# Start-up schedule of the five engines before the first group: two-batch statistics lead, early first-layer products, second PSUM bank for the first means, a separate Vector order for the first top-k pass

A Trainium2 kernel in raw Bass, reviewed for correctness before it was run.

## The reference

~~~python
import numpy as np
import jax
import jax.numpy as jnp
def _softmax(x, axis=-1):
    return jax.nn.softmax(x, axis=axis)
def _gelu(x):
    return jax.nn.gelu(x, approximate=True)
def _silu(x):
    return jax.nn.silu(x)
def _sigmoid(x):
    return jax.nn.sigmoid(x)
def _layernorm(x, axis=-1, eps=1e-05):
    m = jnp.mean(x, axis=axis, keepdims=True)
    v = jnp.var(x, axis=axis, keepdims=True)
    return (x - m) / jnp.sqrt(v + eps)
def _scatter_add(tgt, idx, src, axis=0):
    return tgt.at[idx].add(src)
def _segment_sum(src, seg, n):
    return jax.ops.segment_sum(src, seg, n)
kernel_name = 'mk_adj_preln_d1_adj_r2_b8da49'
def setup_inputs(seed: int=0):
    np.random.seed(seed)
    _w = jnp.asarray
    def _rec_inputs():
        import jax
        import jax.numpy as jnp
        _gk = jax.random.key(seed)
        x = 7.22e-05 + 1 * jax.random.normal(jax.random.fold_in(_gk, 1), (32, 256, 1024), jnp.float32)
        _w = (1.0 + jnp.arange(256, dtype=jnp.float32)) ** (-0.5)
        _w = _w / _w.mean()
        _pij = jnp.clip(0.0078125 * _w[:, None] * _w[None, :], 0.0, 1.0)
        _a = jax.random.uniform(jax.random.fold_in(_gk, 2), (256, 256)) < _pij
        _a = jnp.logical_or(_a, jnp.swapaxes(_a, -1, -2))
        _a = jnp.logical_or(_a, jnp.eye(256, dtype=bool))
        _af = _a.astype(jnp.float32)
        _af = _af * jax.random.uniform(jax.random.fold_in(_gk, 3), (256, 256), jnp.float32, 0.05, 0.0885215)
        adj = _af
        return (x, adj)
    x, adj = _rec_inputs()
    def _L0_gnn_setup():
        import jax, jax.numpy as jnp
        import numpy as np
        B, S, N = (8, 256, 1024)
        HID = 256
        K = 8
        def _construct_adj(x, k):
            Bn, Sn, Nn = x.shape
            fv = x.mean(axis=1)
            nf = fv / jnp.linalg.norm(fv, axis=1, keepdims=True)
            sim = nf[:, :, None] * nf[:, None, :]
            kk = min(k, Nn - 1)
            _, idx = jax.lax.top_k(sim, kk + 1)
            idx = idx[..., 1:]
            b_ix = jnp.arange(Bn)[:, None, None]
            r_ix = jnp.arange(Nn)[None, :, None]
            adj = jnp.zeros((Bn, Nn, Nn), x.dtype).at[b_ix, r_ix, idx].set(1.0)
            adj = jnp.maximum(adj, jnp.swapaxes(adj, 1, 2))
            d = jnp.arange(Nn)
            adj = adj.at[:, d, d].set(1.0)
            return adj
        def _gc(x, adj, W, b):
            deg = adj.sum(axis=2, keepdims=True)
            deg = jnp.where(deg == 0, jnp.ones_like(deg), deg)
            h = x @ W.T + b
            return jnp.einsum('bij,bjh->bih', adj / deg, h)
        key = jax.random.key(seed)
        k0, k1, k2 = jax.random.split(key, 3)
        x = jax.random.normal(k0, (B, S, N), jnp.float32)
        W1 = jax.random.normal(k1, (HID, S), jnp.float32) * 0.02
        b1 = jnp.zeros((HID,), jnp.float32)
        W2 = jax.random.normal(k2, (S, HID), jnp.float32) * 0.02
        b2 = jnp.zeros((S,), jnp.float32)
        return {'x': x, 'W1': W1, 'b1': b1, 'W2': W2, 'b2': b2}
    _L0_gnn_all = _L0_gnn_setup()
    _L0_gnn_in = {k: v for k, v in _L0_gnn_all.items() if k in ('b1', 'b2')}
    del _L0_gnn_all
    return {'x': x, 'adj': adj, 'L0_gnn_b1': _L0_gnn_in['b1'], 'L0_gnn_b2': _L0_gnn_in['b2']}
def reference(x, adj, L0_gnn_b1, L0_gnn_b2):
    import jax
    import jax.numpy as jnp
    def _L0_gnn_ref(x, W1, b1, W2, b2):
        import jax, jax.numpy as jnp
        import numpy as np
        B, S, N = (8, 256, 1024)
        HID = 256
        K = 8
        def _construct_adj(x, k):
            Bn, Sn, Nn = x.shape
            fv = x.mean(axis=1)
            nf = fv / jnp.linalg.norm(fv, axis=1, keepdims=True)
            sim = nf[:, :, None] * nf[:, None, :]
            kk = min(k, Nn - 1)
            _, idx = jax.lax.top_k(sim, kk + 1)
            idx = idx[..., 1:]
            b_ix = jnp.arange(Bn)[:, None, None]
            r_ix = jnp.arange(Nn)[None, :, None]
            adj = jnp.zeros((Bn, Nn, Nn), x.dtype).at[b_ix, r_ix, idx].set(1.0)
            adj = jnp.maximum(adj, jnp.swapaxes(adj, 1, 2))
            d = jnp.arange(Nn)
            adj = adj.at[:, d, d].set(1.0)
            return adj
        def _gc(x, adj, W, b):
            deg = adj.sum(axis=2, keepdims=True)
            deg = jnp.where(deg == 0, jnp.ones_like(deg), deg)
            h = x @ W.T + b
            return jnp.einsum('bij,bjh->bih', adj / deg, h)
        adj = _construct_adj(x, K)
        xr = jnp.swapaxes(x, 1, 2)
        h = jax.nn.relu(_gc(xr, adj, W1, b1))
        h = _gc(h, adj, W2, b2)
        return jnp.swapaxes(h, 1, 2)
    h = jnp.maximum(_layernorm(x, axis=-1), 0.0)
    x = x + _L0_gnn_ref(h, adj, L0_gnn_b1, adj, L0_gnn_b2)
    return x
_drawn_inputs = setup_inputs
def setup_inputs(seed=0):
    import zlib
    import numpy as np
    out = dict(_drawn_inputs(seed))
    spreads = {'L0_gnn_b1': (0.0, 0.555), 'L0_gnn_b2': (0.0, 0.1)}
    factors = {}
    for name, (base, spread) in spreads.items():
        noise = np.random.default_rng([zlib.crc32(name.encode()), seed]).standard_normal(out[name].shape)
        drawn = base * np.exp(spread * noise) if base else spread * noise
        out[name] = jnp.asarray(drawn.astype(out[name].dtype))
    for name, factor in factors.items():
        out[name] = (out[name] * factor).astype(out[name].dtype)
    return out
~~~

## The kernel before

This version passed the check below.

Parts that the change does not touch are left out, as marked.

~~~python
import concourse.bass as bass
from concourse import mybir
from concourse.alu_op_type import AluOpType as ALU
from contextlib import ExitStack
ACT = mybir.ActivationFunctionType
AX = mybir.AxisListType
F32 = mybir.dt.float32
F16 = mybir.dt.float16
BF16 = mybir.dt.bfloat16
U32 = mybir.dt.uint32
B, S, N = 32, 256, 1024
P = 128
KC = S // P
HALF = 512
NH = N // HALF
TOPK = 8
NC = 8
NU = TOPK
U0 = 1
DEG = float(TOPK + 1)
EPS = 1e-5
BIG = 2.0 ** 100
PAD = 8
TK = 9
LANES = 32
PARTS = 3
GB = P // LANES
SIZES = (4,) * 8
NG = len(SIZES)
FIRST = [sum(SIZES[:g]) for g in range(NG)]
GROUP = [g for g in range(NG) for _ in range(SIZES[g])]
LANE = [n - FIRST[GROUP[n]] for n in range(B)]
NX, NHL, NHF = 12, 10, 3
RB = 8
RG = 3
HMAX = 32.0
TINY = 2.0 ** -40
ROOM = 2.0 ** 14
CLASS_WANT = (1, -2, 0, -3)
UMARK = 16.0
def node_class_constants():
    import numpy as np
    lanes = np.arange(P)
    cls, part, b = lanes % NC, (lanes % LANES) // NC, lanes // LANES
    live = part < PARTS
    want = np.where(live, np.array(CLASS_WANT)[cls % 4] + UMARK * (cls // 4), 99).astype(np.float32)
    neg1 = np.where(live & (part >= 1), -1, 0)
    neg2 = np.where(live & (part == 2), -1, 0)
    plain = np.where(live & (cls == 0), 1, 0)
    shut = np.where(live & (cls != 0), -BIG, 0)
# ... lines 51 to 59 left out
    for p in range(P):
        if part[p] == 0:
            pick[p, 0, b[p], cls[p]] = 1
            pick[p, 1, b[p], :] = coef[cls[p]]
            isu[p, b[p]] = cls[p] == 4
    base = np.zeros((P, 96), np.float32)
    base[:, 32:64] = np.tile(const, GB)
    return np.concatenate([head, pick.reshape(P, -1), base, isu], 1).astype(np.float32)
C_WANT, C_NEG1, C_NEG2, C_PLAIN, C_SHUT, C_PICK = 0, 1, 2, 3, 4, 5
C_BASE = C_PICK + 64
C_ISU = C_BASE + 96
C_ALL = C_ISU + GB
def gnn_kernel(nc, x, adj_t, bias1, bias1_row, bias2_row, consts, out):
    x_v = x.rearrange("b (k p) n -> b p k n", p=P)
    out_v = out.rearrange("b (k p) n -> b p k n", p=P)
    with ExitStack() as ctx:
        def sb(name, shape, dt=F32):
            return ctx.enter_context(nc.sbuf_tensor(name, shape, dt))
        def sem(name):
            return ctx.enter_context(nc.semaphore(name))
# ... lines 80 to 141 left out
        ps = [ctx.enter_context(nc.psum_tensor(f"ps{i}", [P, KC, HALF], F32)) for i in range(3)]
        pf = ctx.enter_context(nc.psum_tensor("pf", [P, HALF], F32))
        pm = ctx.enter_context(nc.psum_tensor("pm", [P, HALF], F32))
# ... lines 145 to 206 left out
        def batches(g):
            return range(FIRST[g], FIRST[g] + SIZES[g])
        def is_group(g):
            return 0 <= g < NG
        def is_batch(n):
            return 0 <= n < B
        def ends(g):
            if g < 0:
                return 0
            return FIRST[g] + SIZES[g] if g < NG else B
        def front(g, q):
            if g + 1 >= NG:
                return None
            n = max(ends(g + 1) - 1, 0) + q
            stop = max(ends(g + 2) - 1, 0) if g + 2 < NG else B
            return n if n < stop else None
        def unit(g, i):
            of = NH * SIZES[g]
            layer, u = (1, i) if i < of else (2, i - of)
            return layer, FIRST[g] + u // NH, u % NH
        def units(g, q):
            return [unit(g, i) for i in range(q * SIZES[g], (q + 1) * SIZES[g])] if is_group(g) else []
        def place(layer, n, half):
            g = GROUP[n]
            return 2 * NH * FIRST[g] + (layer - 1) * NH * SIZES[g] + NH * LANE[n] + half
        def unit_of_place(i):
            g = max(k for k in range(NG) if 2 * NH * FIRST[k] <= i)
            return unit(g, i - 2 * NH * FIRST[g])
        def hold(dve, s, value, column):
            dve.wait_ge(s, value)
            dve.memset(spare[:, column:column + 1], 0.0)
        block = ctx.enter_context(nc.Block())
        @block.sync
        def _(sp):
            def load(n):
                for k in range(KC):
                    sp.dma_start(xs[:, n % NX, k], x_v[n, :, k]).then_inc(x_in[n % NX][k], 16)
            load(0)
            for dst, src in ((wt[:], adj_t.rearrange("(k p) o -> p k o", p=P)), (cs[:], consts),
                             (b1[:], bias1), (b1r[:], bias1_row.to_broadcast([P, S])),
                             (b2r[:], bias2_row.to_broadcast([P, S]))):
                sp.dma_start(dst, src).then_inc(loaded, 16)
            for n in range(1, NX):
                load(n)
            for n in range(B):
                sp.wait_ge(done, NH * (n + 1))
                sp.dma_start(out_v[n], xs[:, n % NX]).then_inc(stored[n % NX], 16)
                if n >= 1 and n - 1 + NX < B:
                    sp.wait_ge(stored[(n - 1) % NX], 16 * ((n - 1) // NX + 1))
                    load(n - 1 + NX)
            for n in range(B - NX, B):
                sp.wait_ge(stored[n % NX], 16 * (n // NX + 1))
        @block.tensor
        def _(pe):
            pe.wait_ge(const_ready, 5)
            pe.wait_ge(wabs, 1)
            for k in range(KC):
                last = pe.matmul(pm_r, ones[:], wa[:, k], start=(k == 0), stop=(k == KC - 1))
            last.then_inc(wsum, 1)
            def main(layer, n, half):
                slot, cols = n % NHL, slice(half * HALF, (half + 1) * HALF)
                i = place(layer, n, half)
                if i >= 3:
                    was, m, h = unit_of_place(i - 3)
                    pe.wait_ge(lo2_ready if was == 1 else done, NH * m + h + 1)
                if layer == 1:
                    pe.wait_ge(lo_ready, KC * (n + 1))
                else:
                    pe.wait_ge(lo2_ready, NH * n + half + 1)
                    if half == 0:
                        pe.wait_ge(yu_put, n + 1)
                if i == 0:
                    pe.wait_ge(w_ready, 1)
                for m in range(KC):
                    o = slice(m * P, (m + 1) * P)
                    for k in range(KC):
                        for w, part in ((wh, 0), (wh, 1), (wl, 0)):
                            pe.matmul(ps[i % 3][:, m], w[:, k, o], hl[:, slot, part, k, cols],
                                      start=(k == 0 and w is wh and part == 0), stop=False)
            def rows(layer, n, half):
                g, cols = GROUP[n], slice(half * HALF, (half + 1) * HALF)
                i = place(layer, n, half)
                lanes = slice(LANE[n] * LANES, (LANE[n] + 1) * LANES)
                if half == 0 and n == FIRST[g]:
                    pe.wait_ge(l1w_ready if layer == 1 else l2w_ready, g + 1)
                    pe.wait_ge(onehot_ready, g + 1)
                w = (l1w if layer == 1 else l2w)[:, g % 2]
                for m in range(KC):
                    last = pe.matmul(ps[i % 3][:, m], w[lanes, m * P:(m + 1) * P],
                                     onehot[lanes, g % 2, cols], start=False, stop=True)
                last.then_inc(l1_ps if layer == 1 else l2_ps, 1)
            def means(g, half):
                cols = slice(half * HALF, (half + 1) * HALF)
                pe.wait_ge(lo_ready, KC * ends(g))
                if NH * g + half > 0:
                    pe.wait_ge(fv_copied, NH * g + half)
                for k in range(KC):
                    for part in range(2):
                        for n in batches(g):
                            o = slice(LANE[n] * LANES, (LANE[n] + 1) * LANES)
                            last = pe.matmul(pf[o, :], ones_h[:, 0:LANES], hl[:, n % NHL, part, k, cols],
                                             start=(k == 0 and part == 0), stop=(k == KC - 1 and part == 1))
                last.then_inc(fv_ready, 1)
            def class_sizes(g):
                pe.wait_ge(cr_ready, 2 * (g + 1))
                if g > 0:
                    pe.wait_ge(row_x, 2 * g)
                    pe.wait_ge(v1_ready, KC * g)
                pe.matmul(pm_n, ones_h[:], cr[:], start=True, stop=True).then_inc(n_ready, 1)
            def plain_rows(g):
                pe.wait_ge(q1r_ready, g + 1)
                pe.wait_ge(nd_ready, g + 1)
                for k in range(KC):
                    last = pe.matmul(pm_r, q1r[:, k].rearrange("p b c -> p (b c)"), wt[:, k],
                                     start=(k == 0), stop=(k == KC - 1))
                last.then_inc(row_ps, 1)
            def times_q1(g):
                pe.wait_ge(q1_ready, 4 * (g + 1))
                pe.wait_ge(row_x, 2 * g + 1)
                for m in range(KC):
                    for k in range(KC):
                        last = pe.matmul(pm_q[:, m], wt[:, k, m * P:(m + 1) * P], q1[:, k],
                                         start=(k == 0), stop=(k == KC - 1))
                last.then_inc(wq1_ready, 1)
            def times_q2(g):
                pe.wait_ge(q2_ready, KC * (g + 1))
                pe.wait_ge(v1_ready, KC * (g + 1))
                for k in range(KC):
                    last = pe.matmul(pm_r, q2[:, k].rearrange("p b c -> p (b c)"), wt[:, k],
                                     start=(k == 0), stop=(k == KC - 1))
                last.then_inc(row_ps, 1)
            for g in range(-2, NG):
                for i, u in enumerate(units(g, 0)):
                    main(*u)
                    rows(*u)
                    if i == 0:
                        times_q1(g)
                if is_group(g + 1):
                    means(g + 1, 0)
                if not is_group(g) and is_group(g + 1):
                    means(g + 1, 1)
                for i, u in enumerate(units(g, 1)):
                    main(*u)
                    rows(*u)
                    if i == 0 and is_group(g + 1):
                        means(g + 1, 1)
                third = units(g, 2)
                for u in third[:2]:
                    main(*u)
                if is_group(g):
                    times_q2(g)
                for u in third[2:3]:
                    main(*u)
                for u in third[:3]:
                    rows(*u)
                for u in third[3:]:
                    main(*u)
                    rows(*u)
                fourth = units(g, 3)
                for u in fourth[:1]:
                    main(*u)
                    rows(*u)
                if is_group(g + 1):
                    class_sizes(g + 1)
                for u in fourth[1:-1]:
                    main(*u)
                    rows(*u)
                if is_group(g + 1):
                    plain_rows(g + 1)
                for u in fourth[1:][-1:]:
                    main(*u)
                    rows(*u)
        @block.scalar
        def _(act):
            act.wait_ge(const_ready, 5)
            act.activation(spare[:, 6:7], eps[:], ACT.Sqrt)
            act.wait_ge(loaded, 16 * 5)
            act.activation(wa[:], wt[:], ACT.Abs).then_inc(wabs, 1)
            def prepare():
                act.wait_ge(scale_ready, 1)
                act.activation(wh[:], wt[:], ACT.Copy, scale=scal(S_)).then_inc(w_hi, 1)
            def root(n):
                if not is_batch(n):
                    return
                act.wait_ge(mv_done, KC * (n + 1))
                act.activation(std[:, n % RB], mv[:, n % RB, :, 1], ACT.Sqrt, bias=eps[:]
                               ).then_inc(std_ready, 1)
            def h_chunk(n, k):
                c = KC * n + k
                if k == 0:
                    act.wait_ge(coef_ready, n + 1)
                if c >= NHF:
                    act.wait_ge(lo_ready, c - NHF + 1)
                act.activation(hf[:, c % NHF], xs[:, n % NX, k], ACT.Relu, bias=nbias[:, n % RB, k:k + 1],
                               scale=rstd[:, n % RB, k:k + 1],
                               accum_out=s_all[:, GROUP[n] % RG, LANE[n], k:k + 1]).then_inc(h_ready, 1)
            def h_hi(n, k):
                c = KC * n + k
                act.wait_ge(h_ready, c + 1)
                if n >= NHL:
                    act.wait_ge(l2_ps, NH * (n - NHL + 1))
                act.activation(hl[:, n % NHL, 0, k], hf[:, c % NHF], ACT.Copy).then_inc(hi_ready, 1)
            def means_copy(g, half):
                act.wait_ge(fv_ready, NH * g + half + 1)
                if half == 0 and g > 0:
                    act.wait_ge(topk, TK * g)
                act.activation(fv[:, half * HALF:(half + 1) * HALF], pf[:], ACT.Copy).then_inc(fv_copied, 1)
            def y_hi(n, half):
                i, g = place(1, n, half), GROUP[n]
                act.wait_ge(l1_ps, NH * n + half + 1)
                for m in range(KC):
                    last = act.activation(hl[:, n % NHL, 0, m, half * HALF:(half + 1) * HALF], ps[i % 3][:, m],
                                          ACT.Relu, accum_out=acc[:, g % 2, half, m, LANE[n]:LANE[n] + 1])
                last.then_inc(hi2_ready, 1)
            def class_values(g):
                act.wait_ge(wq1_ready, g + 1)
                if g > 1:
                    act.wait_ge(q2_ready, KC * (g - 1))
                for m in range(KC):
                    act.activation(v1[:, g % 2, m], pm_q[:, m], ACT.Relu, bias=b1[:, m:m + 1]
                                   ).then_inc(v1_ready, 1)
            def split_rows(r):
                act.wait_ge(row_x, r + 1)
                act.activation(ra[:], rx[:], ACT.Copy).then_inc(row_a, 1)
                act.wait_ge(row_t, r + 1)
                act.activation(rb[:], rt[:], ACT.Copy).then_inc(row_b, 1)
            def make_h(n, k):
                if n is not None:
                    h_chunk(n, k)
                    h_hi(n, k)
            for g in range(-2, NG):
                for q in range(4):
                    n = front(g, q)
                    us = units(g, q) if q < 2 else []
                    if q == 0 and g == -2:
                        root(0)
                    make_h(n, 0)
                    if q == 1 and is_group(g + 1):
                        means_copy(g + 1, 0)
                    for u in us[0:1]:
                        y_hi(*u[1:])
                    if q == 0 and is_group(g):
                        class_values(g)
                    make_h(n, 1)
                    for u in us[1:2]:
                        y_hi(*u[1:])
                    if n is not None:
                        root(n + 1)
                    for u in us[2:3]:
                        y_hi(*u[1:])
                    if q == 1 and is_group(g + 1):
                        means_copy(g + 1, 1)
                    for u in us[3:]:
                        y_hi(*u[1:])
                    if g == -2 and q == 1:
                        prepare()
                    if q == 2 and is_group(g):
                        split_rows(2 * g + 1)
                    if q == 3 and is_group(g + 1):
                        split_rows(2 * (g + 1))
        @block.gpsimd
        def _(pool):
            pool.memset(eps[:], EPS).then_inc(const_ready, 1)
            pool.memset(ones[:], 1.0).then_inc(const_ready, 1)
            pool.memset(q1r[:], 0.0).then_inc(const_ready, 1)
            pool.memset(q2[:], 0.0).then_inc(const_ready, 1)
            pool.memset(ones_h[:], 1.0).then_inc(const_ready, 1)
            NEWTON = 6
            def coefs(n):
                if not is_batch(n):
                    return
                base, s = NEWTON * n, n % RB
                var, mean, r = mv[:, s, :, 1], mv[:, s, :, 0], r0[:, s]
                pool.wait_ge(r0_ready, n + 1)
                pool.tensor_tensor(nw[:, 0], r, r, ALU.mult).then_inc(newton, 1)
                pool.tensor_scalar(nw[:, 1], var, EPS, 1.0, ALU.add, ALU.mult).then_inc(newton, 1)
                pool.tensor_scalar(nw[:, 4], mean, -1.0, 0.0, ALU.mult, ALU.add).then_inc(newton, 1)
                pool.wait_ge(newton, base + 2)
                pool.tensor_tensor(nw[:, 2], nw[:, 0], nw[:, 1], ALU.mult).then_inc(newton, 1)
# ... lines 486 to 491 left out
            def gather(n):
                g, j, slot = GROUP[n], LANE[n], n % NHL
                if n == FIRST[g]:
                    pool.wait_ge(idx_ready, g + 1)
# ... lines 496 to 498 left out
                with ExitStack() as regs:
                    at = [regs.enter_context(pool.register(f"at{n}_{t}")) for t in range(TOPK)]
                    pool.reg_load(at, idx[j * LANES:j * LANES + 1, 0:TOPK])
                    for t in range(TOPK):
                        v = pool.snap(at[t], min_val=0, max_val=N - 1)
                        pool.tensor_copy(gat[:, j, t], hl[:, slot, :, :, bass.ds(v, 1)].rearrange(
                            "p a k o -> p a (k o)")).then_inc(gathered, 1)
                pool.tensor_tensor(hu[:, j], hl[:, slot, 0, :, U0:U0 + NU], hl[:, slot, 1, :, U0:U0 + NU],
                                   ALU.add).then_inc(hu_ready, 1)
            def plain_q1(g):
# ... lines 509 to 539 left out
            STEPS = 12
# ... lines 541 to 568 left out
            USTEPS = 7
# ... lines 570 to 593 left out
            def put_u(n):
                g = GROUP[n]
                if n == FIRST[g]:
                    pool.wait_ge(yhl_ready, 2 * (g + 1))
                pool.wait_ge(lo2_ready, NH * n + 1)
                pool.tensor_copy(hl[:, n % NHL, :, :, U0:U0 + NU], yhl[:, LANE[n]]).then_inc(yu_put, 1)
            LATE = 5
            def late_sums(g):
                s, base, o = g % 2, LATE * g, p2
                pool.wait_ge(p2_ready, 4 * (g + 1))
                pool.wait_ge(u_step, USTEPS * (g + 1))
                pool.wait_ge(hi2_ready, NH * ends(g))
                if g > 0:
                    pool.wait_ge(row_ps, 2 * g)
# ... lines 608 to 621 left out
                    dst = q2[:, k, :, 0:PARTS * NC].rearrange("p b (j c) -> p b j c", j=PARTS)
                    wide = [P, GB, PARTS, NC]
                    pool.tensor_tensor(dst, o[:, k].unsqueeze(2).to_broadcast(wide),
                                       kr[:].unsqueeze(2).to_broadcast(wide), ALU.mult).then_inc(q2_ready, 1)
            for g in range(-2, NG):
                for q in range(4):
                    n = front(g, q)
                    if g == -2 and q == 0:
                        coefs(0)
                    if q == 0 and is_group(g):
                        class_sums(g)
                        u_nodes(g)
                    if q < 2:
                        for layer, b, half in units(g, q):
                            if half == 0:
                                put_u(b)
                    if q == 2 and is_group(g):
                        late_sums(g)
                    if q == 2 and is_group(g + 1):
                        for b in batches(g + 1):
                            gather(b)
                    if q == 3 and is_group(g + 1):
                        plain_q1(g + 1)
                    if n is not None:
                        coefs(n + 1)
                    if q == 3 and is_group(g + 1):
                        class_q1(g + 1)
        @block.vector
        def _(dve):
            def stats(n, k):
                if not is_batch(n):
                    return
                dve.wait_ge(x_in[n % NX][k], 16 * (n // NX + 1))
                for half in range(NH):
                    dve.bn_stats(bn[:, n % 2, k, half], xs[:, n % NX, k, half * HALF:(half + 1) * HALF]
                                 ).then_inc(stats_done, 1)
            def mean_var(n):
                if not is_batch(n):
                    return
                hold(dve, stats_done, NH * KC * (n + 1), 0)
                for k in range(KC):
                    dve.bn_aggr(mv[:, n % RB, k], bn[:, n % 2, k].rearrange("p a c -> p (a c)")
                                ).then_inc(mv_done, 1)
            def root_inverse(n):
                if not is_batch(n):
                    return
                dve.wait_ge(std_ready, n + 1)
                dve.reciprocal(r0[:, n % RB], std[:, n % RB]).then_inc(r0_ready, 1)
            def h_lo(n, k):
                if n is None:
                    return
                c = KC * n + k
                dve.wait_ge(hi_ready, c + 1)
                dve.tensor_tensor(hl[:, n % NHL, 1, k], hf[:, c % NHF], hl[:, n % NHL, 0, k], ALU.subtract
                                  ).then_inc(lo_ready, 1)
            def y_lo(n, half):
                cols = slice(half * HALF, (half + 1) * HALF)
                dve.wait_ge(hi2_ready, NH * n + half + 1)
                dve.scalar_tensor_tensor(hl[:, n % NHL, 1, :, cols], ps[place(1, n, half) % 3][:], 0.0,
                                         hl[:, n % NHL, 0, :, cols], ALU.max, ALU.subtract
                                         ).then_inc(lo2_ready, 1)
            def final(n, half):
                cols = slice(half * HALF, (half + 1) * HALF)
                dve.wait_ge(l2_ps, NH * n + half + 1)
                dve.scalar_tensor_tensor(xs[:, n % NX, :, cols], ps[place(2, n, half) % 3][:], scal(S_C2),
                                         xs[:, n % NX, :, cols], ALU.mult, ALU.add).then_inc(done, 1)
            def top_a(g):
                base = TK * g
                dve.wait_ge(fv_copied, NH * (g + 1))
                dve.memset(fv[:, N:N + PAD], -1.0).then_inc(topk, 1)
                hold(dve, topk, base + 1, 1)
                dve.max(top[:, 0], fv[:]).then_inc(topk, 1)
                dve.tensor_scalar(kind[:], fv[:, 0:N], 0.0, None, ALU.is_gt).then_inc(topk, 1)
                dve.wait_ge(topk, base + 3)
                dve.memset(top[:, 0, 1:8], -1.0).then_inc(topk, 1)
            def top_b(g):
                hold(dve, topk, TK * g + 4, 2)
                dve.match_replace(fv[:], top[:, 0], fv[:], -1e-30).then_inc(topk, 1)
            def top_c(g):
                hold(dve, topk, TK * g + 5, 3)
                dve.max(top[:, 1], fv[:]).then_inc(topk, 1)
            def top_d(g):
                hold(dve, topk, TK * g + 6, 4)
                dve.max_index(idx[:], top[:, 1], fv[:]).then_inc(idx_ready, 1)
            def top_e(g):
                hold(dve, idx_ready, g + 1, 5)
                dve.match_replace(fv[:], top[:, 1], fv[:], -3.0).then_inc(topk, 1)
            def kinds(g):
                base = TK * g
                dve.wait_ge(topk, base + 7)
                dve.scalar_tensor_tensor(kind[:], fv[:, 0:N], 0.0, kind[:], ALU.min, ALU.add).then_inc(topk, 1)
                dve.wait_ge(topk, base + 8)
                dve.tensor_scalar(kind[:, U0:U0 + NU], kind[:, U0:U0 + NU], UMARK, None, ALU.add
                                  ).then_inc(topk, 1)
            def classes(g):
                dve.wait_ge(topk, TK * (g + 1))
                dve.tensor_scalar(onehot[:, g % 2], kind[:], cs[:, C_WANT:C_WANT + 1], None, ALU.is_equal,
                                  ALU.add, accum_out=count[:]).then_inc(onehot_ready, 1)
            def class_counts(g):
                dve.wait_ge(onehot_ready, g + 1)
                dve.tensor_scalar(cr[:, 0:64], cs[:, C_PICK:C_PICK + 64], count[:], None, ALU.mult
                                  ).then_inc(cr_ready, 1)
                full = [P, GB, NU]
                dve.tensor_tensor(cr[:, 64:96].rearrange("p (b u) -> p b u", b=GB),
                                  onehot[:, g % 2, U0:U0 + NU].unsqueeze(1).to_broadcast(full),
                                  cs[:, C_ISU:C_ISU + GB].unsqueeze(2).to_broadcast(full), ALU.mult
                                  ).then_inc(cr_ready, 1)
            def class_degrees(g):
                dve.wait_ge(n_ready, g + 1)
                dve.tensor_tensor(nd[:, g % 2], pm_n, cs[:, C_BASE:C_BASE + 96], ALU.add).then_inc(nd_ready, 1)
            def inverse_degrees(g):
                dve.wait_ge(nd_ready, g + 1)
                dve.reciprocal(rdeg[:, g % 2].rearrange("p b c -> p (b c)"), nd[:, g % 2, 32:64]
                               ).then_inc(rdeg_ready, 1)
            def top_sums(g):
                dve.wait_ge(gathered, TOPK * ends(g))
                dve.tensor_reduce(s_t[:], gat[:].rearrange("p b u a k -> p b k (u a)"), AX.X, ALU.add
                                  ).then_inc(sums_ready, 1)
            def u_sums(g):
                dve.wait_ge(hu_ready, ends(g))
                dve.tensor_reduce(s_u[:], hu[:], AX.X, ALU.add).then_inc(sums_ready, 1)
            def rows_x(r):
                dve.wait_ge(row_ps, r + 1)
                dve.tensor_tensor(rx[:], pm_r, (b1r if r % 2 == 0 else b2r)[:], ALU.add).then_inc(row_x, 1)
            def rows_t(r):
                dve.wait_ge(row_a, r + 1)
                dve.scalar_tensor_tensor(rt[:], ra[:], cs[:, C_NEG1:C_NEG1 + 1], rx[:], ALU.mult, ALU.add
                                         ).then_inc(row_t, 1)
            def rows_w(r):
                dve.wait_ge(row_b, r + 1)
                out_w, ready = (l1w, l1w_ready) if r % 2 == 0 else (l2w, l2w_ready)
                dve.scalar_tensor_tensor(out_w[:, r // 2 % 2], rb[:], cs[:, C_NEG2:C_NEG2 + 1], rt[:],
                                         ALU.mult, ALU.add).then_inc(ready, 1)
            def make_scale():
# ... lines 756 to 759 left out
                def settle():
                    dve.wait_ge(scale_step, step[0])
                dve.wait_ge(loaded, 16 * 5)
                then(dve.tensor_reduce(bound[:, 0:1], b1r[:], AX.X, ALU.max))
                then(dve.tensor_reduce(bound[:, 1:2], b1r[:], AX.X, ALU.min))
# ... lines 765 to 778 left out
                power, inverse = expo[:, 1:2].bitcast(F32), expo[:, 2:3].bitcast(F32)
                then(dve.tensor_scalar(scal(S_), inverse, ROOM / 2, None, ALU.mult))
                then(dve.tensor_scalar(scal(S_I), power, 1 / ROOM, None, ALU.mult))
                settle()
                then(dve.tensor_scalar(scal(S_9), scal(S_), DEG, None, ALU.mult))
                then(dve.tensor_scalar(scal(S_9I), scal(S_I), 1 / DEG, None, ALU.mult))
                then(dve.scalar_tensor_tensor(scal(S_99), scal(S_), DEG, scal(S_), ALU.mult, ALU.mult))
                then(dve.scalar_tensor_tensor(scal(S_C2), scal(S_I), 1 / DEG ** 2, scal(S_I), ALU.mult, ALU.mult))
                settle()
                then(dve.tensor_scalar(scal(S_81), scal(S_99), DEG, None, ALU.mult))
                then(dve.tensor_scalar(plain9[:], cs[:, C_PLAIN:C_PLAIN + 1], scal(S_9), None, ALU.mult))
                dve.wait_ge(scale_step, step[0])
                dve.tensor_scalar(b1r[:], b1r[:], plain9[:], cs[:, C_SHUT:C_SHUT + 1], ALU.mult, ALU.add
                                  ).then_inc(scale_ready, 1)
                dve.tensor_scalar(b2r[:], b2r[:], scal(S_81), None, ALU.mult).then_inc(scale_ready, 1)
            def weights_lo():
                dve.wait_ge(w_hi, 1)
                dve.scalar_tensor_tensor(wl[:], wt[:], scal(S_), wh[:], ALU.mult, ALU.subtract).then_inc(w_ready, 1)
            stats(0, 0)
            stats(0, 1)
            mean_var(0)
            root_inverse(0)
            for g in range(-2, NG):
                n, us, to = front(g, 0), units(g, 0), is_group(g + 1)
                for u in units(g - 1, 3)[3:]:
                    final(*u[1:])
                if n is not None:
                    stats(n + 1, 0)
                h_lo(n, 0)
                for u in us[:1]:
                    y_lo(*u[1:])
                if n is not None:
                    stats(n + 1, 1)
                    mean_var(n + 1)
                h_lo(n, 1)
                for u in us[1:2]:
                    y_lo(*u[1:])
                if n is not None:
                    root_inverse(n + 1)
                for u in us[2:]:
                    y_lo(*u[1:])
                n, us = front(g, 1), units(g, 1)
                if g == -2:
                    make_scale()
                if n is not None:
                    stats(n + 1, 0)
                h_lo(n, 0)
                for u in us[:1]:
                    y_lo(*u[1:])
                if n is not None:
                    stats(n + 1, 1)
                    mean_var(n + 1)
                h_lo(n, 1)
                for u in us[1:2]:
                    y_lo(*u[1:])
                if n is not None:
                    root_inverse(n + 1)
                for u in us[2:]:
                    y_lo(*u[1:])
                if to:
                    top_a(g + 1)
                    top_b(g + 1)
                n, us = front(g, 2), units(g, 2)
                if n is not None:
                    stats(n + 1, 0)
                if to:
                    top_c(g + 1)
                    top_d(g + 1)
                h_lo(n, 0)
                if to:
                    top_e(g + 1)
                if is_group(g):
                    rows_x(2 * g + 1)
                if n is not None:
                    stats(n + 1, 1)
                    mean_var(n + 1)
                if is_group(g):
                    rows_t(2 * g + 1)
                h_lo(n, 1)
                if is_group(g):
                    rows_w(2 * g + 1)
                if g == -2:
                    weights_lo()
                for u in us[:2]:
                    final(*u[1:])
                if n is not None:
                    root_inverse(n + 1)
                for u in us[2:3]:
                    final(*u[1:])
                if to:
                    kinds(g + 1)
                for u in us[3:]:
                    final(*u[1:])
                n, us = front(g, 3), units(g, 3)
                if to:
                    classes(g + 1)
                    class_counts(g + 1)
                if n is not None:
                    stats(n + 1, 0)
                h_lo(n, 0)
                for u in us[:1]:
                    final(*u[1:])
                if to:
                    class_degrees(g + 1)
                    inverse_degrees(g + 1)
                    top_sums(g + 1)
                    u_sums(g + 1)
                if n is not None:
                    stats(n + 1, 1)
                    mean_var(n + 1)
                for u in us[1:2]:
                    final(*u[1:])
                h_lo(n, 1)
                if n is not None:
                    root_inverse(n + 1)
                if to:
                    rows_x(2 * (g + 1))
                if to:
                    rows_t(2 * (g + 1))
                for u in us[2:3]:
                    final(*u[1:])
                if to:
                    rows_w(2 * (g + 1))
            for u in units(NG - 1, 3)[3:]:
                final(*u[1:])
_OUT = (B, S, N)
def kernel(x, adj, L0_gnn_b1, L0_gnn_b2):
# ... lines 906 to 917 left out
    args = [nc.dram_tensor(name, a.shape, mybir.dt.from_np(a.dtype), kind="ExternalInput").ap()
            for name, a in arrays.items()]
    out = nc.dram_tensor("out_dram", _OUT, F32, kind="ExternalOutput").ap()
# ... lines 921 to 924 left out
~~~

## The change

The change shortens the pipeline fill before group 0 starts. Batches 0 and 1 are loaded first and their statistics run two batches ahead until batch 6, after which the old lead of one returns. The Tensor engine issues the first three layer-1 products before the row weights exist. It also writes the second half of group 0's means into the idle bank `pm`, so both halves can be copied without waiting on each other. A dedicated Vector sequence, `first_top`, replaces the generic loop body for `g == -1` and puts the top-k chain and row weights on the critical path.

~~~diff
--- before.py
+++ after.py
@@ -32,8 +32,10 @@
 LANE = [n - FIRST[GROUP[n]] for n in range(B)]
 NX, NHL, NHF = 12, 10, 3
 RB = 8
 RG = 3
+AHEAD = 6
+EARLY = 3
 HMAX = 32.0
 TINY = 2.0 ** -40
 ROOM = 2.0 ** 14
 CLASS_WANT = (1, -2, 0, -3)
@@ -219,8 +221,13 @@
                 return None
             n = max(ends(g + 1) - 1, 0) + q
             stop = max(ends(g + 2) - 1, 0) if g + 2 < NG else B
             return n if n < stop else None
+        def lead(n):
+            if n is None or n == AHEAD:
+                return None
+            m = n + 2 if n < AHEAD else n + 1
+            return m if m < B else None
         def unit(g, i):
             of = NH * SIZES[g]
             layer, u = (1, i) if i < of else (2, i - of)
             return layer, FIRST[g] + u // NH, u % NH
@@ -241,13 +248,14 @@
             def load(n):
                 for k in range(KC):
                     sp.dma_start(xs[:, n % NX, k], x_v[n, :, k]).then_inc(x_in[n % NX][k], 16)
             load(0)
+            load(1)
             for dst, src in ((wt[:], adj_t.rearrange("(k p) o -> p k o", p=P)), (cs[:], consts),
                              (b1[:], bias1), (b1r[:], bias1_row.to_broadcast([P, S])),
                              (b2r[:], bias2_row.to_broadcast([P, S]))):
                 sp.dma_start(dst, src).then_inc(loaded, 16)
-            for n in range(1, NX):
+            for n in range(2, NX):
                 load(n)
             for n in range(B):
                 sp.wait_ge(done, NH * (n + 1))
                 sp.dma_start(out_v[n], xs[:, n % NX]).then_inc(stored[n % NX], 16)
@@ -297,19 +305,23 @@
                 last.then_inc(l1_ps if layer == 1 else l2_ps, 1)
             def means(g, half):
                 cols = slice(half * HALF, (half + 1) * HALF)
                 pe.wait_ge(lo_ready, KC * ends(g))
-                if NH * g + half > 0:
+                if g == 0 and half == 1:
+                    pe.wait_ge(scale_ready, 2)
+                elif NH * g + half > 0:
                     pe.wait_ge(fv_copied, NH * g + half)
+                bank = pm if g == 0 and half == 1 else pf
                 for k in range(KC):
                     for part in range(2):
                         for n in batches(g):
                             o = slice(LANE[n] * LANES, (LANE[n] + 1) * LANES)
-                            last = pe.matmul(pf[o, :], ones_h[:, 0:LANES], hl[:, n % NHL, part, k, cols],
+                            last = pe.matmul(bank[o, :], ones_h[:, 0:LANES], hl[:, n % NHL, part, k, cols],
                                              start=(k == 0 and part == 0), stop=(k == KC - 1 and part == 1))
                 last.then_inc(fv_ready, 1)
             def class_sizes(g):
                 pe.wait_ge(cr_ready, 2 * (g + 1))
+                pe.wait_ge(fv_copied, NH * (g + 1))
                 if g > 0:
                     pe.wait_ge(row_x, 2 * g)
                     pe.wait_ge(v1_ready, KC * g)
                 pe.matmul(pm_n, ones_h[:], cr[:], start=True, stop=True).then_inc(n_ready, 1)
@@ -336,12 +348,16 @@
                                      start=(k == 0), stop=(k == KC - 1))
                 last.then_inc(row_ps, 1)
             for g in range(-2, NG):
                 for i, u in enumerate(units(g, 0)):
-                    main(*u)
+                    if g > 0 or i >= EARLY:
+                        main(*u)
                     rows(*u)
                     if i == 0:
                         times_q1(g)
+                if g == -1:
+                    for u in (units(0, 0) + units(0, 1))[:EARLY]:
+                        main(*u)
                 if is_group(g + 1):
                     means(g + 1, 0)
                 if not is_group(g) and is_group(g + 1):
                     means(g + 1, 1)
@@ -379,15 +395,16 @@
         @block.scalar
         def _(act):
             act.wait_ge(const_ready, 5)
             act.activation(spare[:, 6:7], eps[:], ACT.Sqrt)
-            act.wait_ge(loaded, 16 * 5)
-            act.activation(wa[:], wt[:], ACT.Abs).then_inc(wabs, 1)
+            def bounds():
+                act.wait_ge(loaded, 16 * 5)
+                act.activation(wa[:], wt[:], ACT.Abs).then_inc(wabs, 1)
             def prepare():
                 act.wait_ge(scale_ready, 1)
                 act.activation(wh[:], wt[:], ACT.Copy, scale=scal(S_)).then_inc(w_hi, 1)
             def root(n):
-                if not is_batch(n):
+                if n is None:
                     return
                 act.wait_ge(mv_done, KC * (n + 1))
                 act.activation(std[:, n % RB], mv[:, n % RB, :, 1], ACT.Sqrt, bias=eps[:]
                                ).then_inc(std_ready, 1)
@@ -409,9 +426,9 @@
             def means_copy(g, half):
                 act.wait_ge(fv_ready, NH * g + half + 1)
                 if half == 0 and g > 0:
                     act.wait_ge(topk, TK * g)
-                act.activation(fv[:, half * HALF:(half + 1) * HALF], pf[:], ACT.Copy).then_inc(fv_copied, 1)
+                act.activation(fv[:, half * HALF:(half + 1) * HALF], (pm if g == 0 and half == 1 else pf)[:], ACT.Copy).then_inc(fv_copied, 1)
             def y_hi(n, half):
                 i, g = place(1, n, half), GROUP[n]
                 act.wait_ge(l1_ps, NH * n + half + 1)
                 for m in range(KC):
@@ -439,31 +456,39 @@
                     n = front(g, q)
                     us = units(g, q) if q < 2 else []
                     if q == 0 and g == -2:
                         root(0)
+                    if q == 1 and g == -1:
+                        means_copy(0, 0)
+                        means_copy(0, 1)
                     make_h(n, 0)
-                    if q == 1 and is_group(g + 1):
+                    if q == 0 and g == -2:
+                        root(1)
+                    if q == 3 and g == -1:
+                        split_rows(0)
+                    if q == 1 and g >= 0 and is_group(g + 1):
                         means_copy(g + 1, 0)
                     for u in us[0:1]:
                         y_hi(*u[1:])
                     if q == 0 and is_group(g):
                         class_values(g)
                     make_h(n, 1)
                     for u in us[1:2]:
                         y_hi(*u[1:])
-                    if n is not None:
-                        root(n + 1)
+                    if q == 0 and g == -2:
+                        bounds()
+                    root(lead(n))
                     for u in us[2:3]:
                         y_hi(*u[1:])
-                    if q == 1 and is_group(g + 1):
+                    if q == 1 and g >= 0 and is_group(g + 1):
                         means_copy(g + 1, 1)
                     for u in us[3:]:
                         y_hi(*u[1:])
                     if g == -2 and q == 1:
                         prepare()
                     if q == 2 and is_group(g):
                         split_rows(2 * g + 1)
-                    if q == 3 and is_group(g + 1):
+                    if q == 3 and g >= 0 and is_group(g + 1):
                         split_rows(2 * (g + 1))
         @block.gpsimd
         def _(pool):
             pool.memset(eps[:], EPS).then_inc(const_ready, 1)
@@ -472,9 +497,9 @@
             pool.memset(q2[:], 0.0).then_inc(const_ready, 1)
             pool.memset(ones_h[:], 1.0).then_inc(const_ready, 1)
             NEWTON = 6
             def coefs(n):
-                if not is_batch(n):
+                if n is None:
                     return
                 base, s = NEWTON * n, n % RB
                 var, mean, r = mv[:, s, :, 1], mv[:, s, :, 0], r0[:, s]
                 pool.wait_ge(r0_ready, n + 1)
@@ -627,8 +652,9 @@
                 for q in range(4):
                     n = front(g, q)
                     if g == -2 and q == 0:
                         coefs(0)
+                        coefs(1)
                     if q == 0 and is_group(g):
                         class_sums(g)
                         u_nodes(g)
                     if q < 2:
@@ -641,30 +667,29 @@
                         for b in batches(g + 1):
                             gather(b)
                     if q == 3 and is_group(g + 1):
                         plain_q1(g + 1)
-                    if n is not None:
-                        coefs(n + 1)
+                    coefs(lead(n))
                     if q == 3 and is_group(g + 1):
                         class_q1(g + 1)
         @block.vector
         def _(dve):
             def stats(n, k):
-                if not is_batch(n):
+                if n is None:
                     return
                 dve.wait_ge(x_in[n % NX][k], 16 * (n // NX + 1))
                 for half in range(NH):
                     dve.bn_stats(bn[:, n % 2, k, half], xs[:, n % NX, k, half * HALF:(half + 1) * HALF]
                                  ).then_inc(stats_done, 1)
             def mean_var(n):
-                if not is_batch(n):
+                if n is None:
                     return
                 hold(dve, stats_done, NH * KC * (n + 1), 0)
                 for k in range(KC):
                     dve.bn_aggr(mv[:, n % RB, k], bn[:, n % 2, k].rearrange("p a c -> p (a c)")
                                 ).then_inc(mv_done, 1)
             def root_inverse(n):
-                if not is_batch(n):
+                if n is None:
                     return
                 dve.wait_ge(std_ready, n + 1)
                 dve.reciprocal(r0[:, n % RB], std[:, n % RB]).then_inc(r0_ready, 1)
             def h_lo(n, k):
@@ -796,63 +821,102 @@
                 dve.scalar_tensor_tensor(wl[:], wt[:], scal(S_), wh[:], ALU.mult, ALU.subtract).then_inc(w_ready, 1)
             stats(0, 0)
             stats(0, 1)
             mean_var(0)
+            stats(1, 0)
             root_inverse(0)
+            stats(1, 1)
+            mean_var(1)
+            root_inverse(1)
+            def first_top():
+                n = front(-1, 0)
+                stats(lead(n), 0)
+                h_lo(n, 0)
+                h_lo(n, 1)
+                stats(lead(n), 1)
+                mean_var(lead(n))
+                root_inverse(lead(n))
+                top_a(0)
+                top_b(0)
+                n = front(-1, 1)
+                h_lo(n, 0)
+                top_c(0)
+                top_d(0)
+                top_e(0)
+                h_lo(n, 1)
+                kinds(0)
+                classes(0)
+                class_counts(0)
+                stats(lead(n), 0)
+                stats(lead(n), 1)
+                mean_var(lead(n))
+                root_inverse(lead(n))
+                n = front(-1, 2)
+                h_lo(n, 0)
+                class_degrees(0)
+                inverse_degrees(0)
+                h_lo(n, 1)
+                stats(lead(n), 0)
+                stats(lead(n), 1)
+                mean_var(lead(n))
+                root_inverse(lead(n))
+                n = front(-1, 3)
+                top_sums(0)
+                rows_x(0)
+                u_sums(0)
+                rows_t(0)
+                rows_w(0)
+                h_lo(n, 0)
+                h_lo(n, 1)
             for g in range(-2, NG):
+                if g == -1:
+                    first_top()
+                    continue
                 n, us, to = front(g, 0), units(g, 0), is_group(g + 1)
                 for u in units(g - 1, 3)[3:]:
                     final(*u[1:])
-                if n is not None:
-                    stats(n + 1, 0)
+                stats(lead(n), 0)
                 h_lo(n, 0)
                 for u in us[:1]:
                     y_lo(*u[1:])
-                if n is not None:
-                    stats(n + 1, 1)
-                    mean_var(n + 1)
+                stats(lead(n), 1)
+                mean_var(lead(n))
                 h_lo(n, 1)
                 for u in us[1:2]:
                     y_lo(*u[1:])
-                if n is not None:
-                    root_inverse(n + 1)
+                root_inverse(lead(n))
                 for u in us[2:]:
                     y_lo(*u[1:])
                 n, us = front(g, 1), units(g, 1)
                 if g == -2:
                     make_scale()
-                if n is not None:
-                    stats(n + 1, 0)
+                stats(lead(n), 0)
                 h_lo(n, 0)
                 for u in us[:1]:
                     y_lo(*u[1:])
-                if n is not None:
-                    stats(n + 1, 1)
-                    mean_var(n + 1)
+                stats(lead(n), 1)
+                mean_var(lead(n))
                 h_lo(n, 1)
                 for u in us[1:2]:
                     y_lo(*u[1:])
-                if n is not None:
-                    root_inverse(n + 1)
+                root_inverse(lead(n))
                 for u in us[2:]:
                     y_lo(*u[1:])
                 if to:
                     top_a(g + 1)
                     top_b(g + 1)
                 n, us = front(g, 2), units(g, 2)
-                if n is not None:
-                    stats(n + 1, 0)
+                stats(lead(n), 0)
                 if to:
                     top_c(g + 1)
                     top_d(g + 1)
                 h_lo(n, 0)
                 if to:
                     top_e(g + 1)
                 if is_group(g):
                     rows_x(2 * g + 1)
-                if n is not None:
-                    stats(n + 1, 1)
-                    mean_var(n + 1)
+                stats(lead(n), 1)
+                mean_var(lead(n))
                 if is_group(g):
                     rows_t(2 * g + 1)
                 h_lo(n, 1)
                 if is_group(g):
@@ -860,10 +924,9 @@
                 if g == -2:
                     weights_lo()
                 for u in us[:2]:
                     final(*u[1:])
-                if n is not None:
-                    root_inverse(n + 1)
+                root_inverse(lead(n))
                 for u in us[2:3]:
                     final(*u[1:])
                 if to:
                     kinds(g + 1)
@@ -872,26 +935,23 @@
                 n, us = front(g, 3), units(g, 3)
                 if to:
                     classes(g + 1)
                     class_counts(g + 1)
-                if n is not None:
-                    stats(n + 1, 0)
+                stats(lead(n), 0)
                 h_lo(n, 0)
                 for u in us[:1]:
                     final(*u[1:])
                 if to:
                     class_degrees(g + 1)
                     inverse_degrees(g + 1)
                     top_sums(g + 1)
                     u_sums(g + 1)
-                if n is not None:
-                    stats(n + 1, 1)
-                    mean_var(n + 1)
+                stats(lead(n), 1)
+                mean_var(lead(n))
                 for u in us[1:2]:
                     final(*u[1:])
                 h_lo(n, 1)
-                if n is not None:
-                    root_inverse(n + 1)
+                root_inverse(lead(n))
                 if to:
                     rows_x(2 * (g + 1))
                 if to:
                     rows_t(2 * (g + 1))
~~~

## The check

The check is the build for the chip, then a run in the instruction-level simulator with its race detector on. The run must end, and the outputs must be finite and agree with the reference within bounds. The ways it can end:

A. it passes
B. a data race: two accesses to the same memory (SBUF, PSUM or DRAM) that nothing orders, a PSUM bank conflict among them
C. a semaphore race: a wait that different increments can meet, or an increment or clear that is not ordered with a wait and can change what the wait sees
D. deadlock or hang: instructions wait on each other for ever, whether the build finds the cycle, the simulator stops, or the run times out
E. NaN or inf turns up in an output or on the way
F. wrong values: finite, but they differ from the reference by more than the check allows
G. a read of memory that was never written or still holds another tile's data, or an access out of bounds
H. the build refuses the kernel: no space, an operand or instruction that the hardware rules do not allow, or a check of the builder such as low-precision accumulation
I. the chip stops the program with an error

## The review, before the run

**Batch coverage.** `front` gives 0, 1, 2, None for g=-2, then 3..6 for g=-1 and 7..10 for g=0.
- `lead` maps 0..5 to 2..7, 6 to None, 7 to 8, and so on up to 30 to 31; 31 gives None.
- With 0 and 1 done explicitly, `stats`, `mean_var`, `root`, `root_inverse` and `coefs` each run once per batch, in order, on every engine.
- The counts `NH * KC * (n + 1)`, `KC * (n + 1)`, `n + 1` and `NEWTON * n` therefore still hold.

**Ring buffers.** `bn` has two slots. `stats(m, 0)` for m >= 2 always follows `root_inverse(m - 1)`, so its old reader is finished. `stats(1, 0)` before `root_inverse(0)` writes the fresh slot. A lead of two is well inside `RB = 8` for `mv`, `std` and `r0`.

**Start.** Scalar runs `root(0)`, `make_h(0,0)`, `root(1)`, `make_h(0,1)`, `bounds()`, `root(2)`. `make_h(0,0)` needs `coefs(0)`, which needs `root_inverse(0)`, and that precedes `mean_var(1)` on Vector. There is no cycle. The `loaded` wait moved into `bounds()`, which still precedes `prepare` and `class_values`. The Tensor engine still learns of `wt` through `wabs`.

**Bank `pm`.** Its earlier use is the `pm_r` sum read in `make_scale`. `means(0, 1)` waits `scale_ready` at 2, which is the last Vector instruction of that routine.
- All four 32-partition quadrants and 512 columns are written, each opened with `start`, before `means_copy(0, 1)` reads at `fv_ready` 2.
- `class_sizes(0)` overwrites `pm` only after `pe.wait_ge(fv_copied, NH * (g + 1))`, which is 2.
- `pf` is next written by `means(1, 0)` at `fv_copied` 2. No bank conflict found.

**Early products.** `EARLY = 3` issues places 0, 1 and 2 into three fresh `ps` tensors, waiting on `lo_ready` 2, 2, 4 and `w_ready`. In g=0 those `main` calls are skipped and `rows` closes each group with `start=False`. The groups stay open across matmuls to other banks only, so no `start` clears their written bits. By the PSUM page of the Trainium skill, that clearing covers only the bank and quadrants written. Place 3 still waits `lo2_ready` 1. `l1_ps` still follows both `main` and `rows`.

**g=-1 across engines.**
- `h_lo(3,1)` brings `lo_ready` to 8, which releases both `means`, both copies and `top_a(0)`.
- `topk` counts 1, 3, 4, 5, 6, 7, 8, 9 match every wait in the new order. Every `max`, `match_replace` and `max_index` keeps its `hold`.
- `make_h(6,0)` has c=12 and needs `lo_ready` 10, which is `h_lo(4,1)`. It also needs `coefs(6)`, which precedes `gather` on the pool.
- `make_h(6,1)` needs `lo_ready` 11, already met, so `split_rows(0)` between the two chunks cannot block Vector.
- `coefs(7)` follows the gathers and needs `root_inverse(7)`, which precedes `top_sums(0)` on Vector.

**Least trusted place.** `first_top` runs `top_sums(0)`, `rows_x(0)`, `u_sums(0)`. `rows_x(0)` waits `row_ps` 1, hence `plain_rows(0)`, hence `q1r_ready` from `plain_q1(0)`, whose body is left out.
- If `plain_q1` waited for both `sums_ready` increments, Vector would block in front of the instruction that releases it, which is a deadlock.
- A plain row needs only the top-k sum. The split from `class_q1`, with `coefs` between the two, suggests it waits for the first increment only.
- `u_sums` then fills the time while Scalar makes `ra`, a sensible reason for this order.
- The chain continues `rows_t` on `row_a` and `rows_w` on `row_b`, matching `split_rows(0)`.

**After g=0.** The order equals the old one, with `stats(8)` and `root(8)` in q=0. Arithmetic, shapes and allocations are unchanged, so numerics and space give no concern.

Chances: A 0.84, B 0.04, C 0.01, D 0.08, E 0.005, F 0.01, G 0.005, H 0.005, I 0.005.

Forecast: A

## The result

The version failed with a data race.

~~~text
RaceCondition: Single-core race (core 0)
WRITE(nw) without proper synchronization with prior op READ(nw) which is Pool instruction #24, but this WRITE is only synchronized with Pool instructions through #23.
Prior Instruction I-3526 :  PL TensorTensor wait:S[newton]>=12 out=[dt.float32@nbias_set+2:[[16, 128], [1, 2]]] in=[dt.float32@nw_set+8:[[12, 128], [1, 2]], dt.float32@rstd_set+2:[[16, 128], [1, 2]]] op=AluOpType.mult  update:S[coef_ready]++1
Current Instruction I-3530 :  PL TensorScalarPtr out=[dt.float32@nw_set+8:[[12, 128], [1, 2]]] in=[dt.float32@mv_set+8:[[32, 128], [2, 2]], -1, 0] op0=AluOpType.mult reverse0=False op1=AluOpType.add reverse1=False apply_transpose=False is_tensor_scalar_addr=False is_scalar_tensor_tensor=False is_tensor_tensor_scan=False negate_second_output=False  update:S[newton]++1
~~~

## The repair

A later version passed the same check. Against the failing version:

~~~diff
--- before.py
+++ after.py
@@ -497,18 +497,20 @@
             pool.memset(q2[:], 0.0).then_inc(const_ready, 1)
             pool.memset(ones_h[:], 1.0).then_inc(const_ready, 1)
             NEWTON = 6
             def coefs(n):
                 if n is None:
                     return
                 base, s = NEWTON * n, n % RB
                 var, mean, r = mv[:, s, :, 1], mv[:, s, :, 0], r0[:, s]
                 pool.wait_ge(r0_ready, n + 1)
+                if n > 0:
+                    pool.wait_ge(coef_ready, n)
                 pool.tensor_tensor(nw[:, 0], r, r, ALU.mult).then_inc(newton, 1)
                 pool.tensor_scalar(nw[:, 1], var, EPS, 1.0, ALU.add, ALU.mult).then_inc(newton, 1)
                 pool.tensor_scalar(nw[:, 4], mean, -1.0, 0.0, ALU.mult, ALU.add).then_inc(newton, 1)
                 pool.wait_ge(newton, base + 2)
                 pool.tensor_tensor(nw[:, 2], nw[:, 0], nw[:, 1], ALU.mult).then_inc(newton, 1)
                 pool.wait_ge(newton, base + 4)
                 pool.tensor_scalar(nw[:, 3], nw[:, 2], -0.5, 1.5, ALU.mult, ALU.add).then_inc(newton, 1)
                 pool.wait_ge(newton, base + 5)
                 pool.tensor_tensor(rstd[:, s], nw[:, 3], r, ALU.mult).then_inc(newton, 1)
~~~

## Why

**The fault.** In `coefs`, the scratch tile `nw` has no batch index. Each batch reuses it, while `mv`, `r0`, `rstd` and `nbias` rotate through `RB = 8` slots.

The two instructions in the message can be placed by their operands.
- The prior one waits `S[newton]>=12`, which is `NEWTON * 1 + 6`, and writes `nbias_set+2`, slot 1 of two values each. It is the last operation of `coefs(1)`: it reads `nw_set+8`, that is `nw[:, 4]`, and increments only `coef_ready`.
- The current one reads `mv_set+8`, slot 2 of four values each. It is `pool.tensor_scalar(nw[:, 4], mean, -1.0, 0.0, ALU.mult, ALU.add)` in `coefs(2)`.

Why only `nw[:, 4]` is exposed follows from `newton`. The six operations before the last one each increment it. The last one waits for all six, so Pool has seen the readers of `nw[:, 0]` to `nw[:, 3]` finish. That is the "through #23". Only the final read lies outside this count, and the next `coefs` starts with nothing but `pool.wait_ge(r0_ready, n + 1)`.

In the version before, that wait was enough, by a chain through other engines. Scalar ran `root(n + 1)` after `make_h(n, 0)`, and `h_chunk` there holds `act.wait_ge(coef_ready, n + 1)`. Then `std_ready` went to Vector, and `root_inverse(n + 1)` raised `r0_ready`. So when `coefs(n + 1)` passed its wait, the last operation of `coefs(n)` had completed.

The change breaks the chain by replacing that call with `root(lead(n))`, where `lead(n)` is `n + 2` for `n < AHEAD`. Scalar issues `root(2)` after `make_h(0, ...)`, which proves only `coef_ready` 1. So `r0_ready` 3 says that `coefs(0)` is done and says nothing of `coefs(1)`.

The step from `coefs(0)` to `coefs(1)` stays ordered because the new `root(1)` stands after `make_h(n, 0)` for batch 0. By the same count the pairs 2 to 3, 3 to 4, 4 to 5, 5 to 6 and 6 to 7 are also unordered by this chain. The last of these has the gathers between, with some of their lines left out. The run stopped at the first pair, so the others are read from the code. From `root(8)`, issued after `make_h(7, ...)`, the old chain holds again.

**The repair.** `if n > 0:` with `pool.wait_ge(coef_ready, n)` puts the missing order in directly. The n-th increment of `coef_ready` is the completion of the last operation of `coefs(n - 1)`, so its read of `nw[:, 4]` is over before any write of `coefs(n)`. This covers every pair, whatever the lead. It cannot block for ever on itself, because the increment comes from an earlier instruction of the same engine.

It is a true ordering of read before write, not a suppression of the report. The repair diff contains nothing else. The second means bank, the `EARLY` products, `first_top`, the early load of batch 1 and `bounds()` are unchanged in the version that passed, so none of them had to be taken back to clear the fault.

**Not settled.** A second copy of `nw`, indexed by batch parity, would probably also restore the order, since `root(n + 2)` proves `coefs(n)` done. Not run.

## On a chip

Harm is unlikely here, though it is not ruled out: read and write cover the same 128 partitions, and the GPSIMD Engine Reference of the Trainium skill says each core serves its own 16 partitions and starts its share of the next instruction only after finishing its share of the present one. The staleness it reports as measured is for a read of partitions that a different core wrote, which is not this case. If the write did overtake the read, batch 1 would be shifted by batch 2's mean; nothing shown ran on a chip.

## The review in hindsight

The gap is in the paragraph on ring buffers, which ends "A lead of two is well inside `RB = 8` for `mv`, `std` and `r0`." That sentence is true, but the paragraph checked only tiles that rotate by batch and left out `nw`, which `coefs` writes under the same plane numbers for every batch. The earlier line "The counts `NH * KC * (n + 1)`, `KC * (n + 1)`, `n + 1` and `NEWTON * n` therefore still hold" is true, but it speaks of wait values. It says nothing of what releases a buffer.

The instruction that reads `nw[:, 4]` is among the lines left out, so its exact form could not be seen. The question was still open to ask. `nw` has no slot, `coefs` enters on `r0_ready` alone, and in the lines shown `coef_ready` is waited for only by Scalar in `h_chunk`. Tracing `r0_ready` back through `std_ready` to `root` shows that the old order rested on `root(n + 1)` coming after `make_h(n, 0)`. Moving `root` to `n + 2` removes that.

The review did walk the Scalar start as `root(0)`, `make_h(0,0)`, `root(1)`, `make_h(0,1)`, `bounds()`, `root(2)`. It looked there for a cycle and at the moved `loaded` wait, not at what releases `nw`. The same list shows that `root(2)` is issued before any wait on `coef_ready` 2.

## What to carry to other kernels

When a change makes one stage run further ahead, list every scratch buffer of that stage, including those without a batch index, and find what orders each one's last read before its next write. Follow that order through the other engines, because a wait on an input may have protected the scratch only through a round trip that the new lead shortens. The counts that the earlier operations of a sequence raise do not cover its last operation if that operation increments a different semaphore. The race detector counts this even between two instructions of one engine, as here on Pool.
